# Reordering of the tensor and scalar engine steps in the edge phase: radial-network layers, weight scaling, dot products and the window reduction

A Trainium2 kernel in raw Bass, reviewed for correctness before it was run.

## The reference

~~~python
import numpy as np
import jax
import jax.numpy as jnp
def _softmax(x, axis=-1):
    return jax.nn.softmax(x, axis=axis)
def _gelu(x):
    return jax.nn.gelu(x, approximate=True)
def _silu(x):
    return jax.nn.silu(x)
def _sigmoid(x):
    return jax.nn.sigmoid(x)
def _layernorm(x, axis=-1, eps=1e-05):
    m = jnp.mean(x, axis=axis, keepdims=True)
    v = jnp.var(x, axis=axis, keepdims=True)
    return (x - m) / jnp.sqrt(v + eps)
def _scatter_add(tgt, idx, src, axis=0):
    return tgt.at[idx].add(src)
def _segment_sum(src, seg, n):
    return jax.ops.segment_sum(src, seg, n)
kernel_name = 'mk_gnn_resnorm_d1_gnn_r8_366a8a'
def setup_inputs(seed: int=0):
    np.random.seed(seed)
    _w = jnp.asarray
    def _rec_inputs():
        import jax
        import jax.numpy as jnp
        _gk = jax.random.key(seed)
        x = -0.0003713 + 1 * jax.random.normal(jax.random.fold_in(_gk, 1), (6250, 256), jnp.float32)
        src = jax.random.randint(jax.random.fold_in(_gk, 2), (200000,), 0, 6250, jnp.int32)
        dst = jnp.minimum((6250 * jax.random.uniform(jax.random.fold_in(_gk, 3), (200000,)) ** 2.0).astype(jnp.int32), 49999)
        _o = jnp.argsort(dst, stable=True)
        src = src[_o]
        dst = dst[_o]
        edge_attr_16 = -0.000153872 + 1.00011 * jax.random.normal(jax.random.fold_in(_gk, 11), (200000, 16), jnp.float32)
        edge_attr_4 = 0.0007022 + 0.999661 * jax.random.normal(jax.random.fold_in(_gk, 12), (200000, 4), jnp.float32)
        return (x, src, dst, edge_attr_16, edge_attr_4)
    x, src, dst, edge_attr_16, edge_attr_4 = _rec_inputs()
    def _L0_gnn_setup():
        import jax, jax.numpy as jnp
        import numpy as np
        N, E, C, R, HID = (6250, 62500, 64, 16, 64)
        key = jax.random.key(seed)
        ks = jax.random.split(key, 24)
        g = lambda k, shape, s=1.0: jax.random.normal(k, shape, dtype=jnp.float32) * s
        cs = C ** (-0.5)
        inp = {'h': g(ks[0], (N, 4 * C)), 'edge_index': jax.random.randint(ks[1], (2, E), 0, N), 'edge_sh': g(ks[2], (E, 4)), 'edge_rbf': g(ks[3], (E, R)), 'W_up0': g(ks[4], (C, C), cs), 'W_up1': g(ks[5], (C, C), cs), 'M1': g(ks[6], (R, HID), R ** (-0.5)), 'M2': g(ks[7], (HID, HID), HID ** (-0.5)), 'M3': g(ks[8], (HID, HID), HID ** (-0.5)), 'M4': g(ks[9], (HID, 4 * C), HID ** (-0.5)), 'W_lin0': g(ks[10], (C, C), cs), 'W_lin1': g(ks[11], (C, C), cs), 'Wsc0': g(ks[12], (C, C), cs), 'Wsc1': g(ks[13], (C, C), cs), 'Wc0': g(ks[14], (C, 5)), 'Wc1': g(ks[15], (C, 4)), 'WB0': g(ks[16], (C, C), cs), 'WB1': g(ks[17], (C, C), cs), 'gamma0': jnp.ones((C,), jnp.float32), 'beta0': jnp.zeros((C,), jnp.float32), 'gamma1': jnp.ones((C,), jnp.float32)}
        return inp
    _L0_gnn_all = _L0_gnn_setup()
    _L0_gnn_in = {k: v for k, v in _L0_gnn_all.items() if k in ('W_up0', 'W_up1', 'M1', 'M2', 'M3', 'M4', 'W_lin0', 'W_lin1', 'Wsc0', 'Wsc1', 'Wc0', 'Wc1', 'WB0', 'WB1', 'gamma0', 'beta0', 'gamma1')}
    del _L0_gnn_all
    return {'x': x, 'src': src, 'dst': dst, 'edge_attr_16': edge_attr_16, 'edge_attr_4': edge_attr_4, 'L0_gnn_W_up0': _L0_gnn_in['W_up0'], 'L0_gnn_W_up1': _L0_gnn_in['W_up1'], 'L0_gnn_M1': _L0_gnn_in['M1'], 'L0_gnn_M2': _L0_gnn_in['M2'], 'L0_gnn_M3': _L0_gnn_in['M3'], 'L0_gnn_M4': _L0_gnn_in['M4'], 'L0_gnn_W_lin0': _L0_gnn_in['W_lin0'], 'L0_gnn_W_lin1': _L0_gnn_in['W_lin1'], 'L0_gnn_Wsc0': _L0_gnn_in['Wsc0'], 'L0_gnn_Wsc1': _L0_gnn_in['Wsc1'], 'L0_gnn_Wc0': _L0_gnn_in['Wc0'], 'L0_gnn_Wc1': _L0_gnn_in['Wc1'], 'L0_gnn_WB0': _L0_gnn_in['WB0'], 'L0_gnn_WB1': _L0_gnn_in['WB1'], 'L0_gnn_gamma0': _L0_gnn_in['gamma0'], 'L0_gnn_beta0': _L0_gnn_in['beta0'], 'L0_gnn_gamma1': _L0_gnn_in['gamma1']}
def reference(x, src, dst, edge_attr_16, edge_attr_4, L0_gnn_W_up0, L0_gnn_W_up1, L0_gnn_M1, L0_gnn_M2, L0_gnn_M3, L0_gnn_M4, L0_gnn_W_lin0, L0_gnn_W_lin1, L0_gnn_Wsc0, L0_gnn_Wsc1, L0_gnn_Wc0, L0_gnn_Wc1, L0_gnn_WB0, L0_gnn_WB1, L0_gnn_gamma0, L0_gnn_beta0, L0_gnn_gamma1):
    import jax
    import jax.numpy as jnp
    def _L0_gnn_ref(h, edge_index, edge_sh, edge_rbf, W_up0, W_up1, M1, M2, M3, M4, W_lin0, W_lin1, Wsc0, Wsc1, Wc0, Wc1, WB0, WB1, gamma0, beta0, gamma1):
        import jax, jax.numpy as jnp
        import numpy as np
        N, E, C, R, HID = (6250, 62500, 64, 16, 64)
        n = h.shape[0]
        h0 = h[:, :C]
        h1 = h[:, C:].reshape(n, C, 3)
        up0 = h0 @ W_up0
        up1 = jnp.einsum('ncx,cd->ndx', h1, W_up1)
        r = jax.nn.silu(edge_rbf @ M1)
        r = jax.nn.silu(r @ M2)
        r = jax.nn.silu(r @ M3)
        tpw = (r @ M4).reshape(-1, 4, C)
        snd, rcv = (edge_index[0], edge_index[1])
        x0 = up0[snd]
        x1 = up1[snd]
        sh0 = edge_sh[:, 0]
        sh1 = edge_sh[:, 1:]
        inv3 = 1.0 / jnp.sqrt(jnp.float32(3.0))
        m0e = tpw[:, 0] * x0 * sh0[:, None] + tpw[:, 3] * jnp.einsum('ecx,ex->ec', x1, sh1) * inv3
        m1e = tpw[:, 1][:, :, None] * x0[:, :, None] * sh1[:, None, :] + tpw[:, 2][:, :, None] * x1 * sh0[:, None, None]
        msg0 = jax.ops.segment_sum(m0e, rcv, num_segments=n)
        msg1 = jax.ops.segment_sum(m1e, rcv, num_segments=n)
        A0 = msg0 @ W_lin0
        A1 = jnp.einsum('ncx,cd->ndx', msg1, W_lin1)
        sc0 = h0 @ Wsc0
        sc1 = jnp.einsum('ncx,cd->ndx', h1, Wsc1)
        vv = jnp.sum(A1 * A1, -1)
        B0 = Wc0[:, 0] * A0 + Wc0[:, 1] * A0 * A0 + Wc0[:, 2] * vv + Wc0[:, 3] * A0 ** 3 + Wc0[:, 4] * A0 * vv
        B1 = (Wc1[:, 0] + Wc1[:, 1] * A0 + Wc1[:, 2] * A0 * A0 + Wc1[:, 3] * vv)[..., None] * A1
        o0 = B0 @ WB0 + sc0
        o1 = jnp.einsum('ncx,cd->ndx', B1, WB1) + sc1
        eps = jnp.float32(1e-05)
        mu = jnp.mean(o0, 0)
        xc = o0 - mu
        var = jnp.mean(xc * xc, 0)
        n0 = xc * jax.lax.rsqrt(var + eps) * gamma0 + beta0
        nrm1 = jnp.mean(jnp.sum(o1 * o1, -1) / 3.0, 0)
        n1 = o1 * (jax.lax.rsqrt(nrm1 + eps) * gamma1)[None, :, None]
        return jnp.concatenate([n0, n1.reshape(n, 3 * C)], -1)
    edge_index = jnp.stack([src, dst])
    x = _layernorm(x + _L0_gnn_ref(x, edge_index, edge_attr_4, edge_attr_16, L0_gnn_W_up0, L0_gnn_W_up1, L0_gnn_M1, L0_gnn_M2, L0_gnn_M3, L0_gnn_M4, L0_gnn_W_lin0, L0_gnn_W_lin1, L0_gnn_Wsc0, L0_gnn_Wsc1, L0_gnn_Wc0, L0_gnn_Wc1, L0_gnn_WB0, L0_gnn_WB1, L0_gnn_gamma0, L0_gnn_beta0, L0_gnn_gamma1), axis=-1)
    return x
_drawn_inputs = setup_inputs
def setup_inputs(seed=0):
    import zlib
    import numpy as np
    out = dict(_drawn_inputs(seed))
    spreads = {'L0_gnn_gamma0': (1.0, 0.2), 'L0_gnn_beta0': (0.0, 0.1), 'L0_gnn_gamma1': (1.0, 0.2)}
    factors = {'L0_gnn_Wsc0': 8.0, 'L0_gnn_Wsc1': 8.0}
    for name, (base, spread) in spreads.items():
        noise = np.random.default_rng([zlib.crc32(name.encode()), seed]).standard_normal(out[name].shape)
        drawn = base * np.exp(spread * noise) if base else spread * noise
        out[name] = jnp.asarray(drawn.astype(out[name].dtype))
    for name, factor in factors.items():
        out[name] = (out[name] * factor).astype(out[name].dtype)
    return out
~~~

## The kernel before

This version passed the check below.

Parts that the change does not touch are left out, as marked.

~~~python
from contextlib import ExitStack
import concourse.bass as bass
from concourse import mybir
from concourse.alu_op_type import AluOpType as ALU
ACT = mybir.ActivationFunctionType
AX = mybir.AxisListType
F32 = mybir.dt.float32
I32 = mybir.dt.int32
P = 128
C = 64
J = 4
F = J * C
TG = 8
GE = TG * P
SLOTS = 4
WINDOW = P
EPS = 1e-5
class Shapes:
    def __init__(self, nodes, edges):
        self.nodes = nodes
        self.edges = edges
        self.pairs = 2 * (-(-nodes // (4 * P)))
# ... lines 23 to 25 left out
        self.groups = SLOTS * (-(-edges // (GE * SLOTS)))
        self.tiles = self.groups * TG
        self.padded_edges = self.groups * GE
        self.dump = self.rows
        self.sum_rows = self.rows + P
def at_least(engine, semaphore, value):
    if isinstance(value, int) and value <= 0:
        return
    engine.wait_ge(semaphore, value)
# ... lines 35 to 47 left out
def in_pairs(engine, step, count):
# ... lines 49 to 55 left out
    for n in range(max(4, count - 2), count):
        step(n // 2, n % 2)
def slot_of(i, u, ahead=0):
    return i + (u + ahead) // SLOTS, (u + ahead) % SLOTS
def build(nc, x_cm, src_idx, dst_pt, dst_rows, first_dst, sh_in, rbf_in, weights, out, sizes):
    sz = sizes
    G = sz.groups
    with ExitStack() as top:
        def sem(name):
            return top.enter_context(nc.semaphore(name))
        def keep(name, shape, dt=F32):
            return top.enter_context(nc.sbuf_tensor(name, shape, dt))
        up_dram = nc.dram_tensor("up_rows", (sz.rows, F), F32, kind="Internal").ap()
        sums_dram = nc.dram_tensor("message_sums", (sz.sum_rows, F), F32, kind="Internal").ap()
# ... lines 70 to 84 left out
        lane_col = keep("lane_col", [P, 1])
        rel = keep("rel", [P, sz.tiles])
        dst_f = keep("dst_f", [P, sz.tiles])
        window_rows = keep("window_rows", [P, G], I32)
        lower = keep("lower", [P, P])
        misfit = keep("misfit", [1, 1], I32)
        with ExitStack() as ctx:
            def sb(name, shape, dt=F32):
                return ctx.enter_context(nc.sbuf_tensor(name, shape, dt))
# ... lines 94 to 96 left out
            ones = sb("ones", [P, P])
            dst_i = sb("dst_i", [P, sz.tiles], I32)
            base_i = sb("base_i", [P, G], I32)
            base_f = sb("base_f", [P, G])
            rows_f = sb("rows_f", [P, G])
            far = sb("far", [P, 4])
            CH = 2
            x_ring = [sb(f"x_ring{s}", [P, J, CH * P]) for s in range(2)]
            up_sb = [sb(f"up_sb{s}", [P, CH, 2, J, C]) for s in range(2)]
            up_ps = [[ctx.enter_context(nc.psum_tensor(f"up_ps{s}_{q}", [P, J, 2, C], F32))
                      for q in range(CH)] for s in range(2)]
            count_ps = ctx.enter_context(nc.psum_tensor("count_ps", [P, 1], F32))
# ... lines 109 to 127 left out
            W = weights
# ... lines 129 to 183 left out
                    at_least(act, up_out[s], 32 * i)
                    act.wait_ge(up_done, CH * k + 1)
                    nc.scalar.activation(up_sb[s][:, 0, :, :, :].rearrange("p h j c -> p j h c"),
                                         up_ps[s][0][:, :, :, :], ACT.Copy).then_inc(act_copied, 1)
                    act.wait_ge(act_copied, k + 1)
                    act.wait_ge(dve_copied, k + 1)
                    for h in range(2):
                        act.dma_start(
                            up_dram[bass.ds(k * (CH * P) + h * sz.half, CH * P), :]
                            .rearrange("(q p) f -> p q f", p=P),
                            up_sb[s][:, :, h, :, :].rearrange("p q j c -> p q (j c)"),
                        ).then_inc(up_out[s], 16)
                by_chunk(act, project)
            @block.vector
            def _(dve):
                for w, _name in blocks:
                    nc.vector.memset(w[:, :, :], 0.0)
                nc.vector.memset(w_m1[:, :], 0.0)
                nc.vector.memset(w_m2[:, :], 0.0)
                nc.vector.memset(w_m3[:, :], 0.0)
                nc.vector.memset(w_m4[:, :], 0.0).then_inc(blank, 1)
                nc.vector.memset(zeros[:, :], 0.0).then_inc(zero_made, 1)
                nc.vector.memset(ones[:, :], 1.0)
                nc.vector.memset(eps_col[:, :], EPS).then_inc(dve_step, 1)
                def project(i, s):
                    k = 2 * i + s
                    at_least(dve, up_out[s], 32 * i)
                    dve.wait_ge(up_done, CH * k + 2)
                    nc.vector.tensor_copy(up_sb[s][:, 1, :, :, :].rearrange("p h j c -> p j h c"),
                                          up_ps[s][1][:, :, :, :]).then_inc(dve_copied, 1)
                by_chunk(dve, project)
                dve.wait_ge(patterns, 6)
                nc.vector.tensor_copy(lane_row[:, :], lane_row_i[:, :])
                nc.vector.tensor_copy(lane_col[:, :], lane_col_i[:, :])
                for h in range(2):
                    cols = slice(h * C, (h + 1) * C)
                    nc.vector.tensor_tensor(fold_halves[:, cols], identity[:, 0:C], identity[:, C:P], ALU.add)
                dve.wait_ge(dst_in, 32)
                nc.vector.tensor_copy(dst_f[:, :], dst_i[:, :])
                nc.vector.tensor_copy(base_f[:, :], base_i[:, :]).then_inc(dve_step, 1)
                dve.wait_ge(dve_step, 2)
                nc.vector.tensor_tensor(rel[:, :].rearrange("p (g t) -> p g t", t=TG),
                                        dst_f[:, :].rearrange("p (g t) -> p g t", t=TG),
                                        base_f[:, :].unsqueeze(2).to_broadcast([P, G, TG]), ALU.subtract)
                nc.vector.tensor_scalar(rows_f[:, :], base_f[:, :], lane_col[:, 0:1], None,
                                        ALU.add).then_inc(dve_step, 1)
                dve.wait_ge(dve_step, 3)
                nc.vector.tensor_copy(window_rows[:, :], rows_f[:, :])
                nc.vector.tensor_reduce(far[:, 0:1], rel[:, :], AX.X, ALU.max)
                nc.vector.tensor_reduce(far[:, 1:2], rel[:, :], AX.X, ALU.min).then_inc(dve_step, 1)
                dve.wait_ge(dve_step, 4)
                nc.vector.tensor_scalar(far[:, 2:3], far[:, 0:1], float(WINDOW), None, ALU.is_ge)
                nc.vector.tensor_scalar(far[:, 3:4], far[:, 1:2], 0.0, None, ALU.is_lt).then_inc(dve_step, 1)
                dve.wait_ge(dve_step, 5)
                nc.vector.tensor_tensor(far[:, 0:1], far[:, 2:3], far[:, 3:4], ALU.add).then_inc(far_made, 1)
                dve.wait_ge(counted, 1)
                nc.vector.tensor_copy(misfit[:, :], count_ps[0:1, :]).then_inc(dve_step, 1)
                dve.wait_ge(weights_in, 16 * (16 + 2 * (3 + 4 + 2 + 3)))
                for h in range(2):
                    dots = w_m4[:, h * F + 2 * C:h * F + 3 * C]
                    nc.vector.tensor_scalar(dots, dots, float(3.0 ** -0.5), None, ALU.mult).then_inc(dve_step, 1)
                dve.wait_ge(dve_step, 8)
            @block.tensor
            def _(pe):
                pe.wait_ge(weights_in, 16 * (16 + 2 * (3 + 4 + 2 + 3)))
                def project(i, s):
                    k = 2 * i + s
                    pe.wait_ge(x_in[s], 16 * (i + 1))
                    at_least(pe, act_copied, k - 1)
                    at_least(pe, dve_copied, k - 1)
                    for q in range(CH):
                        for j in range(J):
                            last = nc.tensor.matmul(up_ps[s][q][:, j, :, :],
                                                    x_ring[s][:, j, q * P:(q + 1) * P],
                                                    w_up[:, min(j, 1), :], start=True, stop=True)
                        last.then_inc(up_done, 1)
                by_chunk(pe, project)
                pe.wait_ge(far_made, 1)
                nc.tensor.matmul(count_ps[:, :], ones[:, :], far[:, 0:1], start=True, stop=True).then_inc(counted, 1)
        for general in (False, True):
            edges(nc, sz, general, up_dram, sums_dram, src_idx, dst_rows, sh_in, rbf_in,
                  w_m1, w_m2, w_m3, w_m4, lane_row, lane_col, lower, rel, dst_f, window_rows, misfit)
        node_phase(nc, sz, x_cm, sums_dram, out, identity, fold_halves, w_lin, w_self, w_back,
                   poly0, poly1, affine, eps_col)
def edges(nc, sz, general, up_dram, sums_dram, src_idx, dst_rows, sh_in, rbf_in,
          w_m1, w_m2, w_m3, w_m4, lane_row, lane_col, lower, rel, dst_f, window_rows, misfit):
    G = sz.groups
    tag = "any_" if general else "win_"
    reduce_lag = 2
    copy_lag = 2 if general else 3
    scatter_lag = 5 if general else 6
    per_group = TG if general else 1
    with ExitStack() as ctx:
        def sb(name, shape, dt=F32):
            return ctx.enter_context(nc.sbuf_tensor(tag + name, shape, dt))
        def ps(name, shape):
            return ctx.enter_context(nc.psum_tensor(tag + name, shape, F32))
        def sem(name):
            return ctx.enter_context(nc.semaphore(tag + name))
        idx = [sb(f"idx{s}", [P, TG], I32) for s in range(SLOTS)]
        sh = [sb(f"sh{s}", [P, TG, 4]) for s in range(SLOTS)]
        rbf = [sb(f"rbf{s}", [32, 4 * P]) for s in range(SLOTS)]
        X = [sb(f"X{s}", [P, TG, C + F]) for s in range(SLOTS)]
        hid1 = sb("hid1", [P, 4 * P])
        hid2 = sb("hid2", [P, 4 * P])
        hid3 = [sb(f"hid3_{s}", [P, 4 * P]) for s in range(2)]
        scaled = [sb(f"scaled{s}", [P, TG, 2, C]) for s in range(2)]
        dots = [sb(f"dots{s}", [P, TG, 3, C]) for s in range(2)]
        dot01 = sb("dot01", [P, TG, C])
        part = sb("part", [P, TG, 5, C])
        msg = [sb(f"msg{s}", [P, TG, J, C]) for s in range(2)]
        hot = [sb(f"hot{s}", [P, TG, P]) for s in range(2)]
        sums = [sb(f"sums{s}", [P, F]) for s in range(2)]
        sums_at = [sb(f"sums_at{s}", [P, 1], I32) for s in range(2)]
        if general:
            drow_i = [sb(f"drow_i{s}", [P, TG * P], I32) for s in range(SLOTS)]
            drow_f = sb("drow_f", [P, TG, P])
            before = sb("before", [P, TG, P])
            earlier = sb("earlier", [P, TG])
            spare = sb("spare", [P, TG])
            rows_i = [sb(f"rows_i{s}", [P, TG], I32) for s in range(2)]
        hid_ps = [ps(f"hid_ps{b}", [P, 4 * P]) for b in range(2)]
        tpw_ps = [ps(f"tpw_ps{b}", [P, 2, J, C]) for b in range(4)]
        sum_ps = [ps(f"sum_ps{b}", [P, F]) for b in range(2)]
        loaded = [sem(f"loaded{s}") for s in range(SLOTS)]
        gathered = [sem(f"gathered{s}") for s in range(SLOTS)]
        mm1, mm2, mm3 = sem("mm1"), sem("mm2"), sem("mm3")
        act1, act2, act3 = sem("act1"), sem("act2"), sem("act3")
        mm4 = sem("mm4")
        scaled_done = sem("scaled_done")
        dots_done = sem("dots_done")
        dot01_done, u_done = sem("dot01_done"), sem("u_done")
        part_done = sem("part_done")
        hot_done = sem("hot_done")
        cross_done = sem("cross_done")
        own_done = sem("own_done")
        msg_done = sem("msg_done")
        summed = sem("summed")
        sums_out = sem("sums_out")
        scattered = sem("scattered")
        gathers_cleared, scatters_cleared = sem("gathers_cleared"), sem("scatters_cleared")
        rank_step = sem("rank_step")
        enter = ctx.enter_context(nc.Block())
        block = enter
        n_in = 4 if general else 3
        REDUCE = ((), (), (), range(TG)) if general else ((0, 1), (2, 3, 4), (5, 6), (7,))
        def chosen(engine):
            count = engine.value_load(misfit[0:1, 0:1], min_val=0, max_val=P)
            return engine.If(count > 0 if general else count < 1)
        @block.sync
        def _(sp):
            def step(i, u):
                g = SLOTS * i + u
                if isinstance(g, int) and g >= G:
                    return
                at_least(sp, msg_done, g - SLOTS + 1)
                sp.dma_start(rbf[u][:, :], rbf_in[bass.ds(g * 32, 32), :]).then_inc(loaded[u], 16)
                sp.dma_start(idx[u][:, :], src_idx[bass.ds(g * P, P), :]).then_inc(loaded[u], 16)
                sp.dma_start(sh[u][:, :, :].rearrange("p t k -> p (t k)"),
                             sh_in[bass.ds(g * P, P), :]).then_inc(loaded[u], 16)
                if general:
                    sp.dma_start(drow_i[u][:, :],
                                 dst_rows[bass.ds(g, 1), :].to_broadcast([P, GE])).then_inc(loaded[u], 16)
            with chosen(sp):
                run_steps(sp, step, G, 0)
                sp.wait_ge(scattered, 16 * G * per_group)
        @block.gpsimd
        def _(pool):
            def step(i, u):
                g = SLOTS * i + u
                static = isinstance(g, int)
                if not (static and g >= G):
                    pool.wait_ge(loaded[u], 16 * n_in * (i + 1))
                    at_least(pool, msg_done, g - SLOTS + 1)
                    clear(pool, gathers_cleared)
                    for t in range(TG):
                        pool.indirect_dma_start(
                            out=X[u][:, t, C:C + F], out_offset=None, in_=up_dram[:, :],
                            in_offset=bass.IndirectOffsetOnAxis(ap=idx[u][:, t:t + 1], axis=0),
                        ).then_inc(gathered[u], 16)
                done = g - scatter_lag
                if static and not 0 <= done < G:
                    return
                su = (u - scatter_lag) % 2
                for t in range(per_group):
                    n = done * per_group + t
                    s = t % 2 if general else su
                    pool.wait_ge(sums_out, 2 * (n + 1))
                    at_least(pool, scattered, 16 * n)
                    clear(pool, scatters_cleared)
                    pool.indirect_dma_start(
                        out=sums_dram[:, :],
                        out_offset=bass.IndirectOffsetOnAxis(ap=sums_at[s][:, 0:1], axis=0),
                        in_=sums[s][:, :], in_offset=None, compute_op=ALU.add,
                    ).then_inc(scattered, 16)
            with chosen(pool):
                run_steps(pool, step, G, scatter_lag)
        @block.tensor
        def _(pe):
            def layer1(i, u):
                g = SLOTS * i + u
                pe.wait_ge(loaded[u], 16 * n_in * (i + 1))
                at_least(pe, act2, g)
                nc.tensor.matmul(hid_ps[u % 2][:, :], w_m1[:, :], rbf[u][:, :],
                                 start=True, stop=True).then_inc(mm1, 1)
            def layer2(i, u):
                pe.wait_ge(act1, SLOTS * i + u + 1)
                nc.tensor.matmul(hid_ps[(u + 1) % 2][:, :], w_m2[:, :], hid1[:, :],
                                 start=True, stop=True).then_inc(mm2, 1)
            def layer3(i, u):
                pe.wait_ge(act2, SLOTS * i + u + 1)
                nc.tensor.matmul(hid_ps[u % 2][:, :], w_m3[:, :], hid2[:, :],
                                 start=True, stop=True).then_inc(mm3, 1)
            def layer4(g, u, q):
                if q == 0:
                    pe.wait_ge(act3, g + 1)
                at_least(pe, part_done, 4 * g - 4 + q + 1)
                nc.tensor.matmul(tpw_ps[q][:, :, :, :], hid3[u % 2][:, q * P:(q + 1) * P],
                                 w_m4[:, :], start=True, stop=True).then_inc(mm4, 1)
            def reduce_tiles(g, u, tiles):
                if tiles[0] == 0:
                    pe.wait_ge(hot_done, g + 1)
                    pe.wait_ge(msg_done, g + 1)
                    if not general:
                        at_least(pe, sums_out, 2 * (g - 1))
                for t in tiles:
                    n = g * TG + t
                    if general:
                        at_least(pe, sums_out, 2 * (n - 1))
                    b = t % 2 if general else u % 2
                    done = nc.tensor.matmul(sum_ps[b][:, :], hot[u % 2][:, t, :],
                                            msg[u % 2][:, t, :, :],
                                            start=general or t == 0, stop=general or t == TG - 1)
                    if general:
                        done.then_inc(summed, 1)
                if not general and tiles[-1] == TG - 1:
                    done.then_inc(summed, 1)
            def step(i, u):
                g = SLOTS * i + u
                static = isinstance(g, int)
                ni, nu = slot_of(i, u, 1)
                ahead = not (static and g + 1 >= G)
                here = not (static and g >= G)
                for q in range(4):
                    if ahead and q < 3:
                        (layer1, layer2, layer3)[q](ni, nu)
                    if here:
                        layer4(g, u, q)
                    if REDUCE[q] and not (static and g < reduce_lag):
                        reduce_tiles(g - reduce_lag, (u - reduce_lag) % SLOTS, REDUCE[q])
            with chosen(pe):
                layer1(0, 0)
                layer2(0, 0)
                layer3(0, 0)
                run_steps(pe, step, G, reduce_lag)
        @block.scalar
        def _(act):
            def silu(layer, i, u):
                g = SLOTS * i + u
                ready = (mm1, mm2, mm3)[layer]
                out = (hid1, hid2, hid3[u % 2])[layer]
                bank = hid_ps[(u + layer % 2) % 2]
                act.wait_ge(ready, g + 1)
                nc.scalar.activation(out[:, :], bank[:, :], ACT.Silu).then_inc((act1, act2, act3)[layer], 1)
            def scale_weights(g, u, q):
                if q == 0:
                    at_least(act, own_done, 2 * (g - 1))
                act.wait_ge(mm4, 4 * g + q + 1)
                for h in range(2):
                    t = q + 4 * h
                    done = nc.scalar.activation(scaled[u % 2][:, t, :, :], tpw_ps[q][:, h, 0:2, :],
                                                ACT.Copy, scale=sh[u][:, t, 0:1])
                done.then_inc(scaled_done, 1)
            def dot_products(i, u, tiles):
                g = SLOTS * i + u
                if tiles[0] == 0:
                    act.wait_ge(loaded[u], 16 * n_in * (i + 1))
                    act.wait_ge(gathered[u], 16 * TG * (i + 1))
                    at_least(act, u_done, g - 1)
                for t in tiles:
                    for k in range(3):
                        done = nc.scalar.activation(dots[u % 2][:, t, k, :],
                                                    X[u][:, t, (2 + k) * C:(3 + k) * C],
                                                    ACT.Copy, scale=sh[u][:, t, k + 1:k + 2])
                if tiles[-1] == TG - 1:
                    done.then_inc(dots_done, 1)
            def copy_sums(g, u):
                for t in range(per_group):
                    n = g * per_group + t
                    b = t % 2 if general else u % 2
                    act.wait_ge(summed, n + 1)
                    at_least(act, scattered, 16 * (n - 1))
                    nc.scalar.activation(sums[b][:, :], sum_ps[b][:, :], ACT.Copy).then_inc(sums_out, 1)
                    if general:
                        at = rows_i[u % 2][:, t:t + 1]
                    else:
                        at = window_rows[:, bass.ds(g, 1)]
                    nc.scalar.copy(sums_at[b][:, :], at).then_inc(sums_out, 1)
            def step(i, u):
                g = SLOTS * i + u
                static = isinstance(g, int)
                ni, nu = slot_of(i, u, 1)
                ahead = not (static and g + 1 >= G)
                here = not (static and g >= G)
                for q in range(4):
                    if ahead and q < 3:
                        silu(q, ni, nu)
                    if here:
                        scale_weights(g, u, q)
                    if ahead:
                        dot_products(ni, nu, (2 * q, 2 * q + 1))
                if not (static and not 0 <= g - copy_lag < G):
                    copy_sums(g - copy_lag, (u - copy_lag) % SLOTS)
            with chosen(act):
                silu(0, 0, 0)
                silu(1, 0, 0)
                silu(2, 0, 0)
                dot_products(0, 0, range(TG))
                run_steps(act, step, G, copy_lag)
        @block.vector
        def _(dve):
            def make_hot(g, i, u):
                if general:
                    dve.wait_ge(loaded[u], 16 * n_in * (i + 1))
                at_least(dve, summed, per_group * (g - 1))
                here = (dst_f if general else rel)[:, bass.ds(g * TG, TG)].unsqueeze(2).to_broadcast([P, TG, P])
                if general:
                    nc.vector.tensor_copy(drow_f[:, :, :], drow_i[u][:, :].rearrange("p (t e) -> p t e", t=TG)) \
                        .then_inc(rank_step, 1)
                    dve.wait_ge(rank_step, 4 * g + 1)
                    lanes = drow_f[:, :, :]
                else:
                    lanes = lane_row[:, :].unsqueeze(1).to_broadcast([P, TG, P])
                nc.vector.tensor_tensor(hot[u % 2][:, :, :], lanes, here, ALU.is_equal).then_inc(hot_done, 1)
            def rank(g, u):
                at_least(dve, sums_out, 2 * TG * (g - 1))
                dve.wait_ge(hot_done, g + 1)
                nc.vector.tensor_tensor(before[:, :, :], hot[u % 2][:, :, :],
                                        lower[:, :].unsqueeze(1).to_broadcast([P, TG, P]),
                                        ALU.mult).then_inc(rank_step, 1)
                dve.wait_ge(rank_step, 4 * g + 2)
                nc.vector.tensor_reduce(earlier[:, :], before[:, :, :], AX.X, ALU.add)
                nc.vector.tensor_scalar(spare[:, :], dst_f[:, bass.ds(g * TG, TG)], -1.0,
                                        float(sz.dump), ALU.mult, ALU.add).then_inc(rank_step, 1)
                dve.wait_ge(rank_step, 4 * g + 3)
                nc.vector.tensor_scalar(earlier[:, :], earlier[:, :], 0.0, None, ALU.is_gt)
                nc.vector.tensor_scalar(spare[:, :], spare[:, :], lane_col[:, 0:1], None,
                                        ALU.add).then_inc(rank_step, 1)
                dve.wait_ge(rank_step, 4 * g + 4)
                nc.vector.tensor_tensor(spare[:, :], spare[:, :], earlier[:, :], ALU.mult).then_inc(cross_done, 1)
                dve.wait_ge(cross_done, 2 * g + 1)
                nc.vector.tensor_tensor(rows_i[u % 2][:, :], spare[:, :], dst_f[:, bass.ds(g * TG, TG)], ALU.add)
            def sum_first(g, u):
                dve.wait_ge(dots_done, g + 1)
                nc.vector.tensor_tensor(dot01[:, :, :], dots[u % 2][:, :, 0, :], dots[u % 2][:, :, 1, :],
                                        ALU.add).then_inc(dot01_done, 1)
            def sum_last(g, u):
                dve.wait_ge(dot01_done, g + 1)
                nc.vector.tensor_tensor(X[u][:, :, 0:C], dot01[:, :, :], dots[u % 2][:, :, 2, :],
                                        ALU.add).then_inc(u_done, 1)
            def step(i, u):
                g = SLOTS * i + u
                static = isinstance(g, int)
                if static and g >= G:
                    return
                ahead = not (static and g + 1 >= G)
                nu = (u + 1) % SLOTS
                crosses = 2 * g + 2 if general else g + 1
                x = X[u]
                dve.wait_ge(u_done, g + 1)
                at_least(dve, msg_done, g)
                for q in range(4):
                    dve.wait_ge(scaled_done, 4 * g + q + 1)
                    nc.vector.tensor_tensor(
                        part[:, q::4, 0::4, :], tpw_ps[q][:, :, 2:4, :],
                        x[:, q::4, 0:2 * C].rearrange("p t (b c) -> p t b c", b=2), ALU.mult,
                    ).then_inc(part_done, 1)
                if general:
                    make_hot(g, i, u)
                    rank(g, u)
                at_least(dve, summed, per_group * (g - 1))
                nc.vector.tensor_tensor(msg[u % 2][:, :, 0, :], scaled[u % 2][:, :, 0, :],
                                        x[:, :, C:2 * C], ALU.mult).then_inc(own_done, 1)
                nc.vector.tensor_tensor(msg[u % 2][:, :, 1:4, :],
                                        scaled[u % 2][:, :, 1:2, :].to_broadcast([P, TG, 3, C]),
                                        x[:, :, 2 * C:5 * C].rearrange("p t (k c) -> p t k c", k=3),
                                        ALU.mult).then_inc(own_done, 1)
                dve.wait_ge(part_done, 4 * g + 4)
                nc.vector.tensor_tensor(part[:, :, 1:4, :], part[:, :, 4:5, :].to_broadcast([P, TG, 3, C]),
                                        sh[u][:, :, 1:4].unsqueeze(3).to_broadcast([P, TG, 3, C]),
                                        ALU.mult).then_inc(cross_done, 1)
                if ahead:
                    sum_first(g + 1, nu)
                dve.wait_ge(cross_done, crosses)
                dve.wait_ge(own_done, 2 * g + 2)
                nc.vector.tensor_tensor(msg[u % 2][:, :, :, :], msg[u % 2][:, :, :, :],
                                        part[:, :, 0:4, :], ALU.add).then_inc(msg_done, 1)
                if ahead:
                    sum_last(g + 1, nu)
                if not general:
                    make_hot(g, i, u)
            with chosen(dve):
                sum_first(0, 0)
                sum_last(0, 0)
                run_steps(dve, step, G, 0)
def node_phase(nc, sz, x_cm, sums_dram, out, identity, fold_halves, w_lin, w_self, w_back,
               poly0, poly1, affine, eps_col):
    N = sz.pairs
    with ExitStack() as ctx:
        def sb(name, shape, dt=F32):
            return ctx.enter_context(nc.sbuf_tensor("node_" + name, shape, dt))
        def ps(name, shape):
            return ctx.enter_context(nc.psum_tensor("node_" + name, shape, F32))
        def sem(name):
            return ctx.enter_context(nc.semaphore("node_" + name))
        x = sb("x", [P, J, sz.half])
        o = sb("o", [P, J, sz.half])
        squares = sb("squares", [P, 3, sz.half])
        rows = [sb(f"rows{s}", [P, J, 2, C]) for s in range(2)]
        msg_t = [sb(f"msg_t{s}", [P, J, P]) for s in range(2)]
        a = [sb(f"a{s}", [P, J, P]) for s in range(2)]
        a_sq = [sb(f"a_sq{s}", [P, 3, P]) for s in range(2)]
        b = [sb(f"b{s}", [P, J, P]) for s in range(2)]
        vv = [sb(f"vv{s}", [P, P]) for s in range(2)]
        acc0 = sb("acc0", [P, P])
        acc1 = sb("acc1", [P, P])
        tr_ps = [ps(f"tr_ps{s}", [P, J, P]) for s in range(2)]
        a_ps = [ps(f"a_ps{s}", [P, J, P]) for s in range(2)]
        o_ps = [ps(f"o_ps{s}", [P, J, P]) for s in range(2)]
        stat_ps = ps("stat_ps", [P, 3])
        total = sb("total", [P, 3])
        mean = sb("mean", [P, 2])
        power = sb("power", [P, 2])
        root = sb("root", [P, 2])
        gain = sb("gain", [P, 4])
        shift = sb("shift", [P, 2])
        z = [sb(f"z{s}", [P, J, P]) for s in range(2)]
        bn = [sb(f"bn{s}", [P, 2, 6]) for s in range(2)]
        mv = [sb(f"mv{s}", [P, 2, 2]) for s in range(2)]
        sd = [sb(f"sd{s}", [P, 2]) for s in range(2)]
        rs = [sb(f"rs{s}", [P, 2]) for s in range(2)]
        nb = [sb(f"nb{s}", [P, 2]) for s in range(2)]
        y = [sb(f"y{s}", [P, 2, F]) for s in range(2)]
        x_in = sem("x_in")
        rows_in = [sem(f"rows_in{s}") for s in range(2)]
        turned, turned_out = sem("turned"), sem("turned_out")
        a_done, a_out = sem("a_done"), sem("a_out")
        vv_done, poly_step, b_done = sem("vv_done"), sem("poly_step"), sem("b_done")
        o_done, o_out = sem("o_done"), sem("o_out")
        total0, mean_done, totals12 = sem("total0"), sem("mean_done"), sem("totals12")
        folded, power_done, root_done = sem("folded"), sem("power_done"), sem("root_done")
        gain_step = sem("gain_step")
        z_done, z_turned = sem("z_done"), sem("z_turned")
        bn_step, mv_done, sd_done = sem("bn_step"), sem("mv_done"), sem("sd_done")
        rs_done, nb_done = sem("rs_done"), sem("nb_done")
        moments_cleared = sem("moments_cleared")
# ... lines 640 to 674 left out
        def _(pe):
# ... lines 676 to 688 left out
            def back(n, s):
                at_least(pe, o_out, n - 1)
                here = x[:, :, bass.ds(n * P, P)]
                nc.tensor.matmul(o_ps[s][:, 0, :], w_self[:, 0, :], here[:, 0, :], start=True, stop=False)
                pe.wait_ge(b_done, 2 * n + 2)
                nc.tensor.matmul(o_ps[s][:, 0, :], w_back[:, 0, :], b[s][:, 0, :], start=False, stop=True)
                nc.tensor.matmul(o_ps[s][:, 1:4, :], w_self[:, 1, :], here[:, 1:4, :], start=True, stop=False)
                nc.tensor.matmul(o_ps[s][:, 1:4, :], w_back[:, 1, :], b[s][:, 1:4, :],
                                 start=False, stop=True).then_inc(o_done, 1)
            def forward(i, s):
                n = 2 * i + s
                static = isinstance(n, int)
                if not (static and n + 2 >= N):
                    turn(i + 1, s)
                if not (static and n + 1 >= N):
                    linear(n + 1, 1 - s)
                back(n, s)
# ... lines 706 to 724 left out
        def _(act):
# ... lines 726 to 734 left out
            def forward(i, s):
                n = 2 * i + s
                static = isinstance(n, int)
                if not (static and n + 2 >= N):
                    turn_copy(n + 2, s)
                if not (static and n + 1 >= N):
                    a_copy(n + 1, 1 - s)
                act.wait_ge(o_done, n + 1)
# ... lines 743 to 771 left out
        def _(dve):
# ... lines 773 to 846 left out
            def step(i, s):
                n = 2 * i + s
                static = isinstance(n, int)
                residual(n, s)
                if not (static and n < 1):
                    moments(n - 1, 1 - s)
                    finish(n - 1, 1 - s)
# ... lines 854 to 857 left out
_WEIGHTS = ("W_up0", "W_up1", "M1", "M2", "M3", "M4", "W_lin0", "W_lin1", "Wsc0", "Wsc1", "Wc0", "Wc1",
            "WB0", "WB1", "gamma0", "beta0", "gamma1")
def kernel(x, src, dst, edge_attr_16, edge_attr_4, **layer):
# ... lines 861 to 873 left out
    arrays = {
        "x_cm": x_cm,
        "src_idx": src_p.transpose(0, 2, 1).reshape(sz.groups * P, TG),
        "dst_pt": dst_p.transpose(2, 0, 1).reshape(P, sz.tiles),
        "dst_rows": dst_p.reshape(sz.groups, GE),
        "first_dst": dst_p[:, 0, 0].reshape(1, sz.groups),
# ... lines 880 to 886 left out
    aps = {name: nc.dram_tensor(name + "_dram", a.shape, mybir.dt.from_np(a.dtype), kind="ExternalInput").ap()
           for name, a in arrays.items()}
    out = nc.dram_tensor("out_dram", (sz.rows, F), F32, kind="ExternalOutput").ap()
# ... lines 890 to 895 left out
~~~

## The change

The change replaces the interleaved loop over `q` in the tensor and scalar steps of the edge phase with a written-out order. The tensor engine now issues the last-layer products in pairs between the three hidden layers of the next group. It then reduces a whole earlier group in one run of eight matmuls. The scalar engine follows the same rhythm, placing small pieces of dot-product work while it waits and leaving most of it until after the third activation, so both engines should stall less.

~~~diff
--- before.py
+++ after.py
@@ -325,9 +325,8 @@
         rank_step = sem("rank_step")
         enter = ctx.enter_context(nc.Block())
         block = enter
         n_in = 4 if general else 3
-        REDUCE = ((), (), (), range(TG)) if general else ((0, 1), (2, 3, 4), (5, 6), (7,))
         def chosen(engine):
             count = engine.value_load(misfit[0:1, 0:1], min_val=0, max_val=P)
             return engine.If(count > 0 if general else count < 1)
         @block.sync
@@ -399,15 +398,14 @@
                     pe.wait_ge(act3, g + 1)
                 at_least(pe, part_done, 4 * g - 4 + q + 1)
                 nc.tensor.matmul(tpw_ps[q][:, :, :, :], hid3[u % 2][:, q * P:(q + 1) * P],
                                  w_m4[:, :], start=True, stop=True).then_inc(mm4, 1)
-            def reduce_tiles(g, u, tiles):
-                if tiles[0] == 0:
-                    pe.wait_ge(hot_done, g + 1)
-                    pe.wait_ge(msg_done, g + 1)
-                    if not general:
-                        at_least(pe, sums_out, 2 * (g - 1))
-                for t in tiles:
+            def reduce_group(g, u):
+                pe.wait_ge(hot_done, g + 1)
+                pe.wait_ge(msg_done, g + 1)
+                if not general:
+                    at_least(pe, sums_out, 2 * (g - 1))
+                for t in range(TG):
                     n = g * TG + t
                     if general:
                         at_least(pe, sums_out, 2 * (n - 1))
                     b = t % 2 if general else u % 2
@@ -415,23 +413,30 @@
                                             msg[u % 2][:, t, :, :],
                                             start=general or t == 0, stop=general or t == TG - 1)
                     if general:
                         done.then_inc(summed, 1)
-                if not general and tiles[-1] == TG - 1:
+                if not general:
                     done.then_inc(summed, 1)
             def step(i, u):
                 g = SLOTS * i + u
                 static = isinstance(g, int)
                 ni, nu = slot_of(i, u, 1)
                 ahead = not (static and g + 1 >= G)
                 here = not (static and g >= G)
-                for q in range(4):
-                    if ahead and q < 3:
-                        (layer1, layer2, layer3)[q](ni, nu)
-                    if here:
-                        layer4(g, u, q)
-                    if REDUCE[q] and not (static and g < reduce_lag):
-                        reduce_tiles(g - reduce_lag, (u - reduce_lag) % SLOTS, REDUCE[q])
+                if ahead:
+                    layer1(ni, nu)
+                if here:
+                    layer4(g, u, 0)
+                    layer4(g, u, 1)
+                if ahead:
+                    layer2(ni, nu)
+                if here:
+                    layer4(g, u, 2)
+                    layer4(g, u, 3)
+                if ahead:
+                    layer3(ni, nu)
+                if not (static and g < reduce_lag):
+                    reduce_group(g - reduce_lag, (u - reduce_lag) % SLOTS)
             with chosen(pe):
                 layer1(0, 0)
                 layer2(0, 0)
                 layer3(0, 0)
@@ -484,15 +489,26 @@
                 static = isinstance(g, int)
                 ni, nu = slot_of(i, u, 1)
                 ahead = not (static and g + 1 >= G)
                 here = not (static and g >= G)
-                for q in range(4):
-                    if ahead and q < 3:
-                        silu(q, ni, nu)
-                    if here:
-                        scale_weights(g, u, q)
-                    if ahead:
-                        dot_products(ni, nu, (2 * q, 2 * q + 1))
+                if ahead:
+                    silu(0, ni, nu)
+                    dot_products(ni, nu, (0,))
+                if here:
+                    scale_weights(g, u, 0)
+                    scale_weights(g, u, 1)
+                if ahead:
+                    dot_products(ni, nu, (1,))
+                    silu(1, ni, nu)
+                if here:
+                    scale_weights(g, u, 2)
+                if ahead:
+                    dot_products(ni, nu, (2,))
+                if here:
+                    scale_weights(g, u, 3)
+                if ahead:
+                    silu(2, ni, nu)
+                    dot_products(ni, nu, range(3, TG))
                 if not (static and not 0 <= g - copy_lag < G):
                     copy_sums(g - copy_lag, (u - copy_lag) % SLOTS)
             with chosen(act):
                 silu(0, 0, 0)
~~~

## The check

The check is the build for the chip, then a run in the instruction-level simulator with its race detector on. The run must end, and the outputs must be finite and agree with the reference within bounds. The ways it can end:

A. it passes
B. a data race: two accesses to the same memory (SBUF, PSUM or DRAM) that nothing orders, a PSUM bank conflict among them
C. a semaphore race: a wait that different increments can meet, or an increment or clear that is not ordered with a wait and can change what the wait sees
D. deadlock or hang: instructions wait on each other for ever, whether the build finds the cycle, the simulator stops, or the run times out
E. NaN or inf turns up in an output or on the way
F. wrong values: finite, but they differ from the reference by more than the check allows
G. a read of memory that was never written or still holds another tile's data, or an access out of bounds
H. the build refuses the kernel: no space, an operand or instruction that the hardware rules do not allow, or a check of the builder such as low-precision accumulation
I. the chip stops the program with an error

## The review, before the run

Program order changes on only two engines. The questions are whether a wait now depends on later work, and whether a reuse lost an ordering that the old sequence gave it.

**New orders, step g.**
- PE: L1(g+1), L4(g,0), L4(g,1), L2(g+1), L4(g,2), L4(g,3), L3(g+1), reduce(g-2).
- ACT: silu0(g+1), dots tile 0, scale 0, scale 1, dots 1, silu1, scale 2, dots 2, scale 3, silu2, dots 3–7, copy_sums(g-3) on the window path.

**Deadlock.**
- silu1(g+1) needs L2(g+1), which sits behind L4(g,1). That needs `part_done` 4(g-1)+2, which is DVE work of step g-1.
- scale 2 and scale 3 need L4(g,2) and L4(g,3), which precede L3.
- L3 needs only silu1, which ACT has already issued. silu2 then needs L3.
- reduce(g-2) needs `msg_done` and `hot_done` at g-1 (DVE step g-2), and `sums_out` 2(g-3), which is copy_sums(g-4) in ACT step g-1.
- DVE step g waits `summed` for g-1, met by that reduce. Nothing ahead of the reduce on PE needs DVE's own products of g.
- dots(g+1) now precedes scale(g,0). It waits `u_done` ≥ g, which is sum_last(g-1) in DVE step g-2, and the gather of g+1.
- That gather needs `msg_done` ≥ g-2. Pool reaches it after scatter(g-6), whose sums ACT copied in step g-3.
- copy_sums(g-3) needs scatter(g-5), issued in Pool step g+1 after a gather that needs only msg(g-3). No cycle appears.

**Hidden-layer PSUM banks.**
- L1(n) writes bank n%2 after `at_least(pe, act2, g)`, so silu1(n-1) has read it.
- L2(n) writes the other bank, last read by silu2(n-1). Its own wait is on act1, but `pe.wait_ge(act3, g + 1)` in L4(g,0) still runs before it.
- L3(n) reuses L1's bank. The act1 wait in L2 covers silu0.

**SBUF reuse on ACT.**
- `hid1` is rewritten after silu1 of the previous group waited mm2. `hid2` is rewritten after silu2 waited mm3.
- `hid3[n%2]` was last read by L4(n-2), and scale(n-2,3) waited for that mm4.
- `scaled` is guarded by `own_done` 2(g-1) at q == 0, which still comes first. `dots` is guarded at tile 0.

**tpw_ps.** L4(g,q) waits for part(g-1,q). DVE waited `scaled_done` before that read, so the ACT read is ordered too. Quarters still run 0 to 3 on both engines, so mm4 and `scaled_done` keep 4g+q+1.

**Counts.**
- Tiles (0,), (1,), (2,) and range(3, 8) cover all eight once. Only the first passes `tiles[0] == 0`, and only the last passes `tiles[-1] == TG - 1`. `dots_done` therefore rises once per group.
- The reduce increments `summed` once per window group, on t = 7, and eight times per group on the general path.
- The `start`/`stop` conditions and the slot argument are unchanged. `REDUCE` has no remaining use.

**Edges of the loop.** `ahead` implies `here`, so act3 is always waited before L2. The reduce keeps its lower guard and relies on the same run_steps tail as before.

**General path.** Its reduction was already after L4(g,3), and L3 still precedes it. The lags and rank code are unchanged.

**Least trusted place.** `sum_ps` holds two [128, 256] fp32 tensors of 1 KiB each. reduce(g-2) writes one while copy_sums(g-3) may read the other.

If both lay in one 2 KiB bank, this would be a collision of the kind the Trainium skill's PSUM page describes, and the overlap is now eight matmuls wide. Before, in the steps that still issue L4(g,3), tiles 0–6 were ordered ahead of the copy through mm4, but tile 7 was equally unordered and that version passed. Bank-aligned tensors would make exactly eight banks (2 + 4 + 2), which fits the design. The allocator is not shown, so a small doubt stays.

**Numerics.** Each window still accumulates eight tiles in the same order, so values do not change.

A 91%, B 4%, C 1%, D 2%, E 0.3%, F 1%, G 0.2%, H 0.3%, I 0.2%

Forecast: A

## The result

The version passed the check.

## Which parts matter

Each of these was run through the same check:

- the change without its part at lines 329 to 329 (from `REDUCE = ((), (), (), range(TG)) if general else ((0, 1), (2, 3, 4), (`) of the kernel before: passed the check

## Why

The change moves work in program order on two in-order engines and leaves the semaphore set and the wait formulas alone. The points to check are that no wait comes to depend on work held up behind it, and that each reuse of a buffer is still ordered.

**Waits between the two engines.**
- In step g, PE issues layer1(g+1), quarters 0 and 1, layer2, quarters 2 and 3, layer3, then the reduction of g-2.
- ACT issues silu 0, scales 0 and 1, silu 1, scales 2 and 3, silu 2, with dot products between them.
- Each ACT wait on `mm1` to `mm4` is met by a PE instruction whose own waits are on earlier ACT work, on the loads of g+1, or on DVE step g-1 through `at_least(pe, part_done, 4 * g - 4 + q + 1)`.

**Reduction after layer3.**
- On the window path, `at_least(pe, sums_out, 2 * (g - 1))`, called with g-2, asks for copies through g-4. The last of those copies was issued in ACT step g-1.
- On the general path the order is strict, because `copy_lag` is 2. Tile t=2 of group g-2 waits for the copy of tile 0 of that same group, which stands at the end of ACT step g, after silu 2 of g+1.
- Suppose `layer3` stood after `reduce_group`. On PE, the waiting reduction would precede layer3. On ACT, the waiting silu 2 would precede the copy. PE would wait for the copy and ACT for layer3, a deadlock on that path only (not run).

**Hidden banks.**
- layer1(n) writes the bank that silu 1 of n-1 read, behind `at_least(pe, act2, g)`.
- layer2(n) writes the bank that silu 2 of n-1 read. `pe.wait_ge(act3, g + 1)` in quarter 0 still comes before it.

**ACT buffers.**
- `scaled` is guarded only at q == 0, by `at_least(act, own_done, 2 * (g - 1))`. Quarter 0 is still first. Swapping scales 0 and 1 would leave a write ahead of this guard (not run). That write would still be ordered by a longer chain: its `mm4` wait implies `part_done` of g-1, and DVE step g-1 begins by waiting for `msg_done` of g-2, which follows `own_done` of g-2.
- `dots` is guarded at tile 0 by `at_least(act, u_done, g - 1)`. Of the pieces (0,), (1,), (2,) and range(3, TG), only the first starts at 0 and only the last ends at 7. The guard runs once and `dots_done` rises once per group.
- `scale_weights` reads `sh` without a wait on `loaded`. The dot products of the same group waited for it one ACT step earlier, or in the prologue for group 0. The `mm4` wait covers it as well, because `layer1` of that group waited on `loaded` earlier on PE.

**Counts.** Quarters run 0 to 3 on both engines, so `mm4` and `scaled_done` keep their meaning. `summed` still rises once per window group, or eight times on the general path.

**`sum_ps`.**
- On the window path, the reduction of g-2 and the copy of g-3 use different tensors of 1 KiB per partition each.
- Formerly, in the steps that still issue the quarters of g, only tile 7 of that reduction could overlap that copy. Now all eight tiles can.
- The check passed with the race detector on, which fits separate banks, but the placement is not printed.

**What the runs settle.**
- The whole change passed. It also passed with the old `REDUCE` line kept, so deleting that line has no effect; nothing reads the name any more.
- No run isolates the PE order or the ACT order.
- Near the sparse end the sorted destinations average about 16 edges per node, so 1024 edges span about 64 nodes, inside the window of 128. The general branch was therefore probably not taken. Padding is among the lines left out, so this is not settled.
- No timing is shown.

## On a chip

The Trainium skill's PSUM page says that two engines in one bank and quadrant at once raise an error and can corrupt data. The matmuls into one `sum_ps` tensor may now overlap the ACT copy from the other more widely, so a chip run depends on the two lying in different banks, which the code shown does not state. Whether the new order is faster is also open, since nothing shown measures it.

## The review in hindsight

The forecast was right. The deciding step was writing out both engines' new orders and tracing each wait back to its source, with the finding that "Nothing ahead of the reduce on PE needs DVE's own products of g." Counting the dot-product pieces and the `dots_done` increment closed the other likely slip.

The `sum_ps` doubt was well placed. It compared the old and new overlap, eight tiles against tile 7 alone, and kept a small chance for B.

There are two gaps. The general path got one short paragraph, "L3 still precedes it", without saying why that matters: with `copy_lag` 2, the reduction waits for copies of its own group, so layer3 after it would deadlock. The window path has no such constraint. The review also did not list `sh`, which `scale_weights` reads without a wait of its own on `loaded`. The wait inside `dot_products` of the previous ACT step covers it, and so does the chain through `layer1` and `mm4`, so the omission was harmless here.

## What to carry to other kernels

When a change reorders work on in-order engines, write out both new orders and check that the work which meets each wait does not itself stand behind something that this wait holds up. Check guards that run only on a first piece (`q == 0`, `tiles[0] == 0`) and increments that run only on a last piece: the pieces must still start, end and cover the same set. Where a flag changes the lags, repeat the trace for each value, since an order that is free in one branch can be required in the other. If the reorder widens an overlap in PSUM, confirm that the two tensors are in different banks.
